# A change to a kernel

A Trainium2 kernel in raw Bass. Each change is traced through the code before it is run; then its result is given, and at the end why.

## The inputs

The reference program's inputs, by name, type and shape:

~~~text
x: float32 [8192, 64]
adj: float32 [8192, 8192]
L0_gnn_W: float32 [2, 128, 64]
L1_gnn_weight: float32 [64, 64]
L1_gnn_bias: float32 [64]
L2_gnn_u: float32 [8192, 64]
L3_gnn_W: float32 [64, 128]
~~~

## The kernel

This version passes the check below. Parts that the changes do not touch are left out, as marked.

~~~python
import concourse.bass as bass
from concourse import mybir
from contextlib import ExitStack
N = 8192
F = 64
P = 128
BLOCK = 512
NB = N // BLOCK
TPB = BLOCK // P
SQUARE = 32
QUARTERS = P // SQUARE
SQUARES = BLOCK // SQUARE
HALF = BLOCK // 2
NT = N // P
SWEEPS = 5
GROUP = 4
NGROUPS = NT // GROUP
RING = 8
HELD = 3
KEPT = (14, 15)
FILL_UP = {2: (8, 9, 10, 11, 12, 13), 4: (10, 11, 12, 13)}
FILLS = {2: (1, 1, 3), 4: (1, 0, 2)}
FILL_DOWN = (3, 4, 5, 6)
RETAINED = tuple((NB - 1, j) for j in range(HELD))
FILL_LAST = tuple((NB - 1, j) for j in (3, 4, NB - 1))
DEGREES_LATER = (0, 1, 2, 3, 4, 5, 6, 7, 8)
DEGREES_AT = 10
SHARE = 1.3
AHEAD = 6.0
EARLY_TOGETHER = 2
EPS = 1e-5
P_DROP = 0.1
WITH_OWN_OPERAND = (1, 2, 5)
CONSTS = 7
# ... lines 35 to 37 left out
        self.sweep = r // NB + 1
        at = r % NB
        upwards = self.sweep in (2, 4, 5)
        self.i = i = NB - 1 - at if upwards else at
        self.half = (self.sweep - 1) % 2
        self.own = self.sweep in WITH_OWN_OPERAND
        self.single = {1: [*range(i + 1, NB), i], 3: [] if i in FILL_DOWN else [i], 5: [*range(i, -1, -1)]}.get(self.sweep, [])
        self.double = {1: [*range(max(0, (i - 1) // 2 * 2 - 1), i)], 2: [*range(NB - 1, i, -1)], 3: [*range(i)], 4: [*range(NB - 1, i, -1)]}\
            .get(self.sweep, [])
ROWS = [Row(r) for r in range(SWEEPS * NB)]
ROW_OF = {(row.sweep, row.i): row for row in ROWS}
class Block:
    def __init__(self, number, row, j, kind, first, last):
        self.number, self.row, self.j, self.kind, self.first, self.last = number, row, j, kind, first, last
def make_plan():
    plan, count = [], [0]
    def blocks(row, js, kind, at=None):
        for n, j in enumerate(js):
            plan.extend((at or {}).get(n, []))
            plan.append(("block", Block(count[0], row, j, kind, n == 0, n == len(js) - 1)))
            count[0] += 1
        plan.extend((at or {}).get(len(js), []))
    def late(sweep, i, js):
        blocks(ROW_OF[sweep, i], js, "late")
        plan.append(("added", ROW_OF[sweep, i]))
    def early(i, js):
        blocks(ROW_OF[1, i], js, "early")
        plan.append(("added_both", ROW_OF[1, i]))
    def row_of(row, post_at, hoisted=False):
        n_single = 0 if hoisted else len(row.single)
        total = n_single + len(row.double)
        before = [("post", ROWS[row.r - 1])] if row.r % NB or row.sweep == SWEEPS else []
        if row.double:
            post_at = min(post_at, total - 1)
        at = {n: [] for n in range(total + 1)}
        if n_single == 0:
            at[0].append(("first", row))
        if row.own:
            at[min(1, n_single)].append(("turn", row))
        at[min(post_at, total)] += before
        if row.sweep == 4 and row.i == DEGREES_AT:
            at[min(2, total)].append(("degree", row))
        if n_single:
            at[n_single].insert(0, ("first", row))
        if row.double:
            at[total].append(("doubles", row))
            if n_single:
                blocks(row, row.single, "single", {n: at[n] for n in range(n_single)})
            blocks(row, row.double, "double", {n - n_single: at[n] for n in range(n_single, total + 1)})
        else:
            blocks(row, row.single, "single", at)
    def upwards(sweep, beyond):
        bottom, before = ROW_OF[sweep, NB - 1], ROW_OF[sweep - 1, NB - 1]
        fill = [*FILL_UP[sweep]]
        fills = FILLS[sweep]
        def fill_with(n):
            for _ in range(n):
                i = fill.pop()
                late(sweep, i, [i])
        plan.append(("post", before))
        late(sweep, NB - 2, [NB - 2])
        fill_with(fills[0])
        late(sweep, NB - 1, [NB - 1])
        if bottom.own:
            plan.append(("turn", bottom))
        plan.append(("first", bottom))
        fill_with(fills[1])
        plan.append(("post", bottom))
        fill_with(fills[2])
        for i in range(NB - 2, -1, -1):
            row = ROW_OF[sweep, i]
            if i >= NB - 3:
                plan.append(("first", row))
                if row.own:
                    plan.append(("turn", row))
                if i == NB - 3:
                    fill_with(len(fill))
                    plan.append(("post", ROWS[row.r - 1]))
                blocks(row, row.double, "double")
                plan.append(("doubles", row))
            else:
                row_of(row, 1)
            beyond(i)
    def downwards(row):
        if row.i >= 1 and row.i - 1 not in FILL_UP[row.sweep + 1] and row.i - 1 not in KEPT:
            late(row.sweep + 1, row.i - 1, [row.i - 1])
    waiting = []
    for row in ROWS[:NB]:
# ... lines 126 to 128 left out
        half = (len(below) + 1) // 2
        mine = below[:half] if row.i % 2 else below[half:]
        groups = waiting + [(k, columns) for k in mine]
        waiting = [groups.pop()] if row.i and row.i % 2 == 0 and len(groups) > 1 else []
        n_first = 1 if row.i % 2 else min(EARLY_TOGETHER, len(groups))
        clumps = [groups[:n_first]] if groups else []
# ... lines 135 to 159 left out
        downwards(row)
    upwards(2, lambda i: None)
    first, second, third = ROWS[2 * NB: 2 * NB + 3]
    fill = [*FILL_DOWN]
    blocks(second, second.single, "single")
    plan.append(("post", ROWS[2 * NB - 1]))
    for i in fill[:2]:
        late(3, i, [i])
    blocks(first, first.single, "single")
    plan.append(("first", first))
    late(3, fill[2], [fill[2]])
    plan.append(("post", first))
    plan.append(("first", second))
    blocks(third, third.single, "single")
    late(3, fill[3], [fill[3]])
    blocks(second, second.double, "double")
    plan.append(("doubles", second))
    downwards(second)
    row_of(third, 0, hoisted=True)
    downwards(third)
    for row in ROWS[2 * NB + 3: 3 * NB]:
        row_of(row, 1)
        downwards(row)
    open_blocks = {i: [*range(i, -1, -1)] for i in range(NB)}
    due = [AHEAD]
# ... lines 185 to 195 left out
    for row in ROWS[4 * NB:]:
        row.single = open_blocks[row.i]
# ... lines 198 to 207 left out
        blocks(row, row.single, "single", {min(1, len(row.single)): steps})
        plan.append(("first", row))
    for row in unposted:
        plan.append(("post", row))
    return plan
PLAN = make_plan()
BLOCKS = [block for what, block in PLAN if what == "block"]
ADDED = [row for what, row in PLAN if what in ("added", "added_both")]
DEGREE_BLOCKS = [
    b for b in BLOCKS
    if b.row.sweep == 1 and b.kind == "single" and (b.row.i not in DEGREES_LATER or b.j == b.row.i)
    or b.row.sweep == 2 and b.kind == "double" and b.row.i in DEGREES_LATER
    or b.row.sweep == 3 and b.kind == "double"]
DEGREE_GROUPS = len({b.row.r for b in DEGREE_BLOCKS})
PARTS = 3
def degree_part(row):
    return row.sweep - 1
class Load:
    def __init__(self, place, slot, turn, first):
        self.place, self.slot, self.turn, self.uses = place, slot, turn, [first]
def make_loads():
    loads, of, kept, held, retained, turns = [], [], {}, {}, {}, {}
# ... lines 230 to 237 left out
        elif (i, j) in retained:
# ... lines 239 to 260 left out
LOADS, LOAD_OF = make_loads()
def used(row, kind):
    return next(b.number for b in BLOCKS if b.row is row and b.kind == kind and b.last) + 1
def rows_with_doubles(r):
    return sum(bool(row.double) for row in ROWS[: r + 1])
def rows_with_first(r):
    return sum(bool(row.single or not row.double) for row in ROWS[: r + 1])
def rows_with_own(r):
    return sum(row.own for row in ROWS[: r + 1])
def added_to(row):
    return max([n + 1 for n, of in enumerate(ADDED) if of is row], default=0)
def kinds_with_banks():
    found, counts = [], {}
    for what, of in PLAN:
        kind = "added" if what == "added_both" else what
        if kind in ("added", "turn") or what == "degree":
            found.append((kind, counts.get(kind, 0)))
            counts[kind] = counts.get(kind, 0) + 1
    return found
SPARE_USES = kinds_with_banks()
def make_begun():
    begun, fresh, held_over, count = set(), set(), {}, 0
    for what, of in PLAN:
        if what in ("added", "added_both"):
            for sweep in (1, 2) if what == "added_both" else (of.sweep,):
                if (sweep, of.i) not in begun:
                    fresh.add(("added", count, sweep))
                begun.add((sweep, of.i))
            count += 1
        elif what == "doubles":
            if (of.sweep + 1, of.i) not in begun:
                fresh.add(("doubles", of.r, of.sweep + 1))
            begun.add((of.sweep + 1, of.i))
        elif what == "first":
            held_over[of.r] = (of.sweep, of.i) in begun
    return fresh, held_over
FRESH, HELD_OVER = make_begun()
def gnn_kernel(nc, adj, x, w_both, w_own, bias, u, identity, ones, out):
    f32 = mybir.dt.float32
    ALU = mybir.AluOpType
    ACT = mybir.ActivationFunctionType
    ctx = ExitStack()
    with ctx:
        def sb(name, shape):
            return ctx.enter_context(nc.sbuf_tensor(name, shape, f32))
        def bank(name):
            return ctx.enter_context(nc.psum_tensor(name, [P, BLOCK], f32))
        def sem(name):
            return ctx.enter_context(nc.semaphore(name))
# ... lines 310 to 313 left out
        partial = sb("partial", [P, NB, BLOCK])
# ... lines 315 to 318 left out
        fold_sb = sb("fold_sb", [P, P])
        lane = sb("lane", [P, SQUARE])
        stack = sb("stack", [P, 2, BLOCK])
# ... lines 322 to 335 left out
        rsd = sb("rsd", [P, GROUP])
        eps = sb("eps", [P, 1])
        double_acc = [bank(f"double_acc{i}") for i in range(2)]
        single_acc = [bank(f"single_acc{i}") for i in range(2)]
        natural = [bank(f"natural{i}") for i in range(2)]
        spare = [bank(f"spare{i}") for i in range(2)]
        places = {"ring": ring, "held": held, "kept": kept}
        loaded = {"ring": [sem(f"ring_loaded{i}") for i in range(RING)],
                  "held": [sem(f"held_loaded{i}") for i in range(HELD)],
                  "kept": [sem(f"kept_loaded{i}") for i in range(len(KEPT))]}
        x_loaded = [sem(f"x_loaded{i}") for i in range(NGROUPS)]
        consts_loaded = sem("consts_loaded")
        u_loaded = [sem(f"u_loaded{i}") for i in range(2)]
        out_stored = [sem(f"out_stored{i}") for i in range(2)]
        eps_set = sem("eps_set")
        blocks_used = sem("blocks_used")
# ... lines 352 to 361 left out
        first_taken = sem("first_taken")
        partial_added = sem("partial_added")
        added_taken = sem("added_taken")
        sums_ready = sem("sums_ready")
        natural_taken = sem("natural_taken")
        deg_taken = sem("deg_taken")
# ... lines 368 to 371 left out
        own_ready = sem("own_ready")
# ... lines 373 to 376 left out
        def data_of(b):
            load = LOAD_OF[b.number]
            return places[load.place][:, load.slot, :]
        def wait_loaded(wait_ge, b):
            load = LOAD_OF[b.number]
            wait_ge(loaded[load.place][load.slot], 16 * (load.turn + 1))
        def wait_saved(wait_ge, r):
            first = rows_with_doubles(min(r, NB - 1))
            if r < NB and first:
                wait_ge(partial_added, first)
            if r >= NB and rows_with_doubles(r) > first:
                wait_ge(partial_saved, rows_with_doubles(r) - first)
        def wait_partial(wait_ge, row):
            if row.sweep == 1:
                return
            before = ROW_OF[row.sweep - 1, row.i]
            if before.double:
                wait_saved(wait_ge, before.r)
        def wait_operand(wait_ge, sweep, j):
            if sweep == 1:
                wait_ge(first_ready, j * TPB // GROUP + 1)
            elif sweep == 2:
                wait_ge(tanh_ready, ROW_OF[1, j].r + 1)
            else:
                wait_ge(norm_ready, ROW_OF[sweep - 1, j].r + 1 - NB)
        def tiles(i):
            return slice(i * TPB, (i + 1) * TPB)
        def half_of(half):
            return slice(half * F, (half + 1) * F)
        def nodes_of(half):
            return slice(half * HALF, (half + 1) * HALF)
        block = ctx.enter_context(nc.Block())
        @block.sync
        def _(sp):
            last_in = {}
            for n, load in enumerate(LOADS):
                b = load.uses[0]
                if n < NGROUPS:
                    for g in ([0, 1] if n == 0 else [n + 1] if n + 1 < NGROUPS else []):
                        cut = slice(g * GROUP, (g + 1) * GROUP)
                        sp.dma_start(resid[:, cut, :], x[:, cut, :]).then_inc(x_loaded[g], 16)
                old = last_in.get((load.place, load.slot))
                if old:
                    sp.wait_ge(blocks_used, old.uses[-1].number + 1)
                    if old.uses[0] in DEGREE_BLOCKS:
                        sp.wait_ge(deg_added, DEGREE_BLOCKS.index(old.uses[0]) + 1)
                last_in[load.place, load.slot] = load
                sp.dma_start(places[load.place][:, load.slot, :], adj[b.row.i, b.j])\
                    .then_inc(loaded[load.place][load.slot], 16)
        @block.gpsimd
        def _(pool):
            pool.memset(w_stack[:, 2:4, :], 0.0).then_inc(weights_cleared, 1)
            pool.memset(deg_quarter[:, 1:], 0.0).then_inc(deg_cleared, 1)
            for row in ROWS:
                if row.sweep == 3:
                    pool.wait_ge(norm_ready, row.r - 1 - NB)
                    pool.dma_start(u_in[:, row.r % 2], u[:, tiles(row.i), :]).then_inc(u_loaded[row.r % 2], 16)
        @block.tensor
        def _(pe):
            waited = {}
            def wait_new(semaphore, value):
                if waited.get(semaphore.name, 0) < value:
                    waited[semaphore.name] = value
                    pe.wait_ge(semaphore, value)
            def tiles_of(b):
                return data_of(b).rearrange("p (t i) -> p t i", t=TPB)
            def one_product(b, acc):
                stream = tiles_of(b)
                for t in range(TPB):
                    for h in range(2):
                        last = nc.tensor.matmul(
                            acc[half_of(h), 0:HALF], operand[:, b.j * TPB + t, half_of(b.row.half)],
                            stream[:, t, nodes_of(h)], start=b.first and t == 0, stop=b.last and t == TPB - 1)
                return last
            def single(b):
                if b.first and b.row.r >= 2:
                    wait_new(first_taken, rows_with_first(b.row.r - 2))
                return one_product(b, single_acc[b.row.r % 2])
            uses = [0]
            def next_spare():
                n = uses[0]
                uses[0] += 1
                if n >= 2:
                    what, count = SPARE_USES[n - 2]
                    wait_new({"added": added_taken, "turn": own_ready, "degree": deg_taken}[what], count + 1)
                return spare[n % 2]
            def two_products(b, acc):
                stream = tiles_of(b)
                for t in range(TPB):
                    for half in range(2):
                        last = nc.tensor.matmul(
                            acc[half_of(half), :], operand[:, b.j * TPB + t, half_of(half)], stream[:, t, :],
                            start=b.first and t == 0, stop=b.last and t == TPB - 1)
                return last
            def double(b):
                if b.first and rows_with_doubles(b.row.r - 2):
                    wait_new(sums_ready, rows_with_doubles(b.row.r - 2))
                    wait_saved(wait_new, b.row.r - 2)
                return two_products(b, double_acc[b.row.r % 2])
            group_bank = [None]
            def early_or_late(b):
                if b.first:
                    group_bank[0] = next_spare()
                return (two_products if b.kind == "early" else one_product)(b, group_bank[0])
            def turn(row):
                wait_new(consts_loaded, 16 * CONSTS)
                if row.sweep == SWEEPS:
                    wait_new(own_scaled, row.r + 1 - (SWEEPS - 1) * NB)
                else:
                    wait_operand(wait_new, row.sweep, row.i)
                acc = next_spare()
                for k in range(2):
                    for h in range(2):
                        t = 2 * h + k
                        own = scaled[:, row.r % 2, t, :] if row.sweep == SWEEPS else operand[:, row.i * TPB + t, half_of(row.half)]
                        last = nc.tensor.matmul(acc[half_of(h), k * P:(k + 1) * P], own, ident[:, :], start=True, stop=True)
                last.then_inc(turned, 1)
            def post(row):
                if row.double:
                    wait_new(sums_ready, rows_with_doubles(row.r))
                else:
                    wait_new(first_taken, rows_with_first(row.r))
                wait_new(consts_loaded, 16 * CONSTS)
                if row.own:
                    wait_new(own_ready, rows_with_own(row.r))
                if row.r >= 2:
                    before = ROWS[row.r - 2]
                    if before.sweep <= 2:
                        wait_new(tanh_ready, before.r + 1)
                    else:
                        wait_new(natural_taken, before.r + 1 - 2 * NB)
                acc = natural[row.r % 2]
                for t in range(TPB):
                    for c in range(2):
                        nodes = slice(t * P + c * F, t * P + (c + 1) * F)
                        last = nc.tensor.matmul(acc[half_of(c), t * F:(t + 1) * F], stack[:, row.r % 2, nodes],
                                                w_stack[:, row.sweep - 1, :], start=True, stop=True)
                last.then_inc(posted, 1)
            def degrees():
                wait_new(fold_made, 1)
                wait_new(deg_cleared, 1)
                wait_new(deg_squared, DEGREE_GROUPS)
                acc = next_spare()
                for part in range(PARTS):
                    last = nc.tensor.matmul(acc[:, 0:NB * SQUARES], fold_sb[:, :],
                                            deg_quarter[:, part].rearrange("p i b -> p (i b)"), start=part == 0, stop=part == PARTS - 1)
                last.then_inc(deg_summed, 1)
            for what, of in PLAN:
                if what == "block":
                    wait_operand(wait_new, of.row.sweep, of.j)
                    if of.kind in ("double", "early"):
                        wait_operand(wait_new, of.row.sweep + 1, of.j)
                    wait_loaded(wait_new, of)
                    multiply = {"single": single, "double": double, "early": early_or_late, "late": early_or_late}
                    multiply[of.kind](of).then_inc(blocks_used, 1)
                elif what in ("turn", "post"):
                    {"turn": turn, "post": post}[what](of)
                elif what == "degree":
                    degrees()
        @block.scalar
        def _(act):
            deviations = [0]
            def deviation(n, slot):
                deviations[0] += 1
                act.wait_ge(var_ready, deviations[0])
                nc.scalar.activation(sd[:, slot, 0:n], moments[:, slot, 0:n, 1], ACT.Sqrt, bias=eps[:, 0:1]).then_inc(sd_ready, 1)
            def scale_own(row):
                wait_operand(act.wait_ge, row.sweep, row.i)
                act.wait_ge(deg_taken, 1)
                for t in range(TPB):
                    last = nc.scalar.activation(scaled[:, row.r % 2, t], operand[:, row.i * TPB + t, half_of(row.half)],
                                                ACT.Copy, scale=deg_plus[:, row.i, t:t + 1])
                last.then_inc(own_scaled, 1)
            act.wait_ge(eps_set, 1)
            for g in range(2):
                deviation(GROUP, g % 2)
            act.wait_ge(weights_cleared, 1)
            upper, lower = half_of(0), half_of(1)
            act.dma_start(w_stack[upper, 0:SWEEPS:2, :], w_both[upper, 0:SWEEPS:2, :]).then_inc(consts_loaded, 16)
            act.dma_start(w_stack[lower, 0, :], w_own[upper, 0, :]).then_inc(consts_loaded, 16)
            act.dma_start(w_stack[upper, 1, :], w_own[lower, 0, :]).then_inc(consts_loaded, 16)
            act.dma_start(w_stack[lower, 1:4:2, :], w_both[lower, 1:4:2, :]).then_inc(consts_loaded, 16)
            act.dma_start(w_stack[lower, 4, :], w_own[lower, 1, :]).then_inc(consts_loaded, 16)
            for to, of in ((bias_sb, bias), (ident, identity)):
                act.dma_start(to[:], of[:]).then_inc(consts_loaded, 16)
            for g in range(2, NGROUPS):
                deviation(GROUP, g % 2)
            for what, row in PLAN:
                if what == "block":
                    continue
                slot = row.r % 2
                if what == "doubles" and row.sweep > 1:
                    act.wait_ge(blocks_used, used(row, "double"))
                    other = half_of(1 - row.half)
                    nc.scalar.copy(partial[other, row.i, :], double_acc[slot][other, :]).then_inc(partial_saved, 1)
                elif what == "turn":
                    if row.r == (SWEEPS - 1) * NB:
                        scale_own(row)
                        scale_own(ROWS[row.r + 1])
                    act.wait_ge(turned, rows_with_own(row.r))
                    use = SPARE_USES.index(("turn", rows_with_own(row.r) - 1))
                    for h in range(2):
                        last = nc.scalar.copy(stack[half_of(1 - row.half), slot, nodes_of(h)], spare[use % 2][half_of(h), 0:HALF])
                    last.then_inc(own_ready, 1)
                    if row.sweep == SWEEPS and row.i >= 2:
                        scale_own(ROWS[row.r + 2])
                elif what == "post":
                    if row.sweep <= 2:
                        act.wait_ge(posted, row.r + 1)
                        got = natural[slot][:, 0:TPB * F].rearrange("p (t f) -> p t f", t=TPB)
                        to = operand[:, tiles(row.i), F:2 * F] if row.sweep == 1 else tanh_out[:, slot]
                        nc.scalar.activation(to, got, ACT.Tanh).then_inc(tanh_ready, 1)
                    if row.sweep in (2, 3, 4):
                        deviation(TPB, 0)
                    if row.sweep == SWEEPS:
                        act.wait_ge(natural_taken, row.r + 1 - 2 * NB)
                        act.dma_start(out[:, tiles(row.i), :], result[:, slot]).then_inc(out_stored[slot], 16)
            for s in out_stored:
                act.wait_ge(s, 16 * NB // 2)
        @block.vector
        def _(dve):
            steps = [0]
            def link(instruction):
                steps[0] += 1
                instruction.then_inc(step, 1)
                dve.wait_ge(step, steps[0])
            norms = [0]
            def variances(values, n, slot):
                for t in range(n):
                    last = nc.vector.bn_stats(stats[:, slot, t, :], values[:, t, :])
                link(last)
                for t in range(n):
                    last = nc.vector.bn_aggr(moments[:, slot, t, :], stats[:, slot, t, :])
                last.then_inc(var_ready, 1)
            def normalize(values, n, slot):
                norms[0] += 1
                dve.wait_ge(sd_ready, norms[0])
# ... lines 614 to 618 left out
            def first_variances(g):
                dve.wait_ge(x_loaded[g], 16)
                variances(resid[:, g * GROUP:(g + 1) * GROUP, :], GROUP, g % 2)
            def first_operand(g):
                if g + 1 < NGROUPS:
                    first_variances(g + 1)
                cut = slice(g * GROUP, (g + 1) * GROUP)
                normalize(resid[:, cut, :], GROUP, g % 2)
                nc.vector.tensor_scalar_max(operand[:, cut, 0:F], centred[:, :, :], 0.0).then_inc(first_ready, 1)
            def make_folding():
                dve.wait_ge(consts_loaded, 16 * CONSTS)
                link(nc.vector.reduce_sum(lane[:, :], ident[:, :].rearrange("p (q r) -> p r q", q=QUARTERS),
                                          axis=mybir.AxisListType.X))
                nc.vector.tensor_copy(fold_sb[:, :].rearrange("p (q r) -> p q r", q=QUARTERS),
                                      lane[:, :].unsqueeze(1).to_broadcast([P, QUARTERS, SQUARE])).then_inc(fold_made, 1)
            folds = [0]
            def add_degrees(n, b):
                acc, data = deg_part[:, :], data_of(b)
                fresh = n == 0 or DEGREE_BLOCKS[n - 1].row is not b.row
                if fresh and n:
                    dve.wait_ge(deg_squared, folds[0])
                wait_loaded(dve.wait_ge, b)
                if fresh:
                    nc.vector.tensor_tensor(acc, data[:, 0:2 * BLOCK], data[:, 2 * BLOCK:], ALU.add)\
                        .then_inc(deg_added, 1)
                else:
                    link(nc.vector.tensor_tensor(acc, acc, data[:, 0:2 * BLOCK], ALU.add))
                    nc.vector.tensor_tensor(acc, acc, data[:, 2 * BLOCK:], ALU.add).then_inc(deg_added, 1)
                dve.wait_ge(deg_added, n + 1)
                if n + 1 == len(DEGREE_BLOCKS) or DEGREE_BLOCKS[n + 1].row is not b.row:
                    folds[0] += 1
                    nc.vector.tensor_tensor(acc[:, 0:BLOCK], acc[:, 0:BLOCK], acc[:, BLOCK:], ALU.add)\
                        .then_inc(deg_folded, 1)
                    dve.wait_ge(deg_folded, folds[0])
                    nc.vector.transpose(acc[:, BLOCK:], acc[:, 0:BLOCK]).then_inc(deg_turned, 1)
                    dve.wait_ge(deg_turned, folds[0])
                    if folds[0] == 1:
                        dve.wait_ge(deg_cleared, 1)
                    nc.vector.reduce_sum(deg_quarter[:, degree_part(b.row), b.row.i, :],
                                         acc[:, BLOCK:].rearrange("p (b c) -> p b c", c=SQUARE),
                                         axis=mybir.AxisListType.X).then_inc(deg_squared, 1)
            def add_to(to, got, fresh):
                if fresh:
                    return nc.vector.tensor_copy(to, got)
                return nc.vector.tensor_tensor(to, got, to, ALU.add)
            def take_first(row):
# ... lines 665 to 669 left out
                if row.single:
                    dve.wait_ge(blocks_used, used(row, "single"))
                wait_partial(dve.wait_ge, row)
                if added_to(row):
                    dve.wait_ge(added_taken, added_to(row))
                if not row.single:
                    last = nc.vector.tensor_copy(stack[part, row.r % 2, :], partial[part, row.i, :])
                else:
                    got = single_acc[row.r % 2]
                    for h in range(2):
# ... lines 680 to 682 left out
                        else:
                            last = nc.vector.tensor_copy(to, got[half_of(h), 0:HALF])
                last.then_inc(first_taken, 1)
            def take_doubles(row):
                part, other = half_of(row.half), half_of(1 - row.half)
                got = double_acc[row.r % 2]
                if row.single:
                    dve.wait_ge(blocks_used, used(row, "double"))
                    dve.wait_ge(first_taken, rows_with_first(row.r))
                    before = stack[part, row.r % 2, :]
                else:
                    dve.wait_ge(posted, row.r - 1)
                    wait_partial(dve.wait_ge, row)
                    if added_to(row):
                        dve.wait_ge(added_taken, added_to(row))
                    dve.wait_ge(blocks_used, used(row, "double"))
                    before = partial[part, row.i, :]
                last = nc.vector.tensor_tensor(stack[part, row.r % 2, :], got[part, :], before, ALU.add)
                last.then_inc(sums_ready, 1)
                if row.sweep == 1:
                    add_to(partial[other, row.i, :], got[other, :], ("doubles", row.r, row.sweep + 1) in FRESH)\
                        .then_inc(partial_added, 1)
            def take_added(row, number, count):
                dve.wait_ge(blocks_used, number + 1)
                wait_partial(dve.wait_ge, row)
                if count:
                    dve.wait_ge(added_taken, count)
                got = spare[SPARE_USES.index(("added", count)) % 2]
                for h in range(2):
                    last = add_to(partial[half_of(row.half), row.i, nodes_of(h)], got[half_of(h), 0:HALF],
                                  ("added", count, row.sweep) in FRESH)
                last.then_inc(added_taken, 1)
            def take_both(row, number, count):
                dve.wait_ge(blocks_used, number + 1)
                if count:
                    dve.wait_ge(added_taken, count)
                got = spare[SPARE_USES.index(("added", count)) % 2]
                add_to(partial[:, row.i, :], got[:, :], ("added", count, 1) in FRESH).then_inc(added_taken, 1)
            def take_degrees():
                dve.wait_ge(deg_summed, 1)
                got = spare[SPARE_USES.index(("degree", 0)) % 2][:, 0:NB * SQUARES]\
                    .rearrange("p (i t q) -> p i t q", i=NB, q=QUARTERS)
                for q in range(QUARTERS):
                    part = slice(q * SQUARE, (q + 1) * SQUARE)
                    last = nc.vector.tensor_scalar_add(deg_plus[part], got[part, :, :, q], 1.0)
                last.then_inc(deg_taken, 1)
                dve.wait_ge(deg_taken, 1)
                link(nc.vector.reciprocal(rdeg[:, :], deg_plus[:, :, :].rearrange("p i t -> p (i t)")))
            def finish(row):
                slot, k = row.r % 2, row.r % NB
                got = natural[slot][:, 0:TPB * F].rearrange("p (t f) -> p t f", t=TPB)
                value = resid[:, tiles(row.i), :]
                if row.sweep == 2:
                    dve.wait_ge(tanh_ready, row.r + 1)
                    link(nc.vector.tensor_tensor(value, value, tanh_out[:, slot], ALU.add))
                if row.sweep == 3:
                    dve.wait_ge(u_loaded[slot], 16 * (k // 2 + 1))
                    dve.wait_ge(consts_loaded, 16 * CONSTS)
                    nc.vector.tensor_scalar(keep[:, :, :], u_in[:, slot], P_DROP, 1.0 / (1.0 - P_DROP),
                                            ALU.is_ge, ALU.mult)
                    with_bias = bias_sb[:, :].unsqueeze(1).to_broadcast([P, TPB, F])
                    link(nc.vector.tensor_tensor(value, value, with_bias, ALU.add))
                if row.sweep in (3, 4):
                    dve.wait_ge(posted, row.r + 1)
                    nc.vector.tensor_tensor(value, got, value, ALU.add).then_inc(natural_taken, 1)
                    dve.wait_ge(natural_taken, row.r + 1 - 2 * NB)
                if row.sweep in (2, 4):
                    variances(value, TPB, 0)
                    normalize(value, TPB, 0)
                    nc.vector.tensor_scalar_max(operand[:, tiles(row.i), 0:F], centred[:, 0:TPB, :], 0.0)\
                        .then_inc(norm_ready, 1)
                if row.sweep == 3:
                    variances(value, TPB, 0)
                    normalize(value, TPB, 0)
                    nc.vector.scalar_tensor_tensor(operand[:, tiles(row.i), F:2 * F], centred[:, 0:TPB, :], 0.0,
                                                   keep[:, :, :], ALU.max, ALU.mult).then_inc(norm_ready, 1)
                if row.sweep == SWEEPS:
                    dve.wait_ge(posted, row.r + 1)
                    if k >= 2:
                        dve.wait_ge(out_stored[slot], 16 * (k // 2))
                    for t in range(TPB):
                        at = row.i * TPB + t
                        last = nc.vector.scalar_tensor_tensor(result[:, slot, t], got[:, t, :], rdeg[:, at:at + 1],
                                                              value[:, t, :], ALU.mult, ALU.add)
                    last.then_inc(natural_taken, 1)
            nc.vector.memset(eps[:, :], EPS).then_inc(eps_set, 1)
            first_variances(0)
            for g in range(NGROUPS):
                first_operand(g)
            count = 0
            for what, of in PLAN:
                if what == "block":
                    number = of.number
                    if of in DEGREE_BLOCKS:
                        add_degrees(DEGREE_BLOCKS.index(of), of)
                elif what == "first":
                    take_first(of)
                    if of.r == 2 * NB:
                        make_folding()
                elif what == "doubles":
                    take_doubles(of)
                elif what == "added":
                    take_added(of, number, count)
                    count += 1
                elif what == "added_both":
                    take_both(of, number, count)
                    count += 1
                elif what == "post" and of.sweep > 1:
                    finish(of)
                elif what == "degree":
                    take_degrees()
def kernel(x, adj, L0_gnn_W, L1_gnn_weight, L1_gnn_bias, L2_gnn_u, L3_gnn_W):
    import numpy as np
    from concourse import bacc
    from concourse.bass_utils import run_bass_kernel_spmd
    def by_partition(a):
        return np.ascontiguousarray(np.asarray(a).reshape(NT, P, F).transpose(1, 0, 2))
    w0, w1 = np.asarray(L0_gnn_W)
    w3 = np.asarray(L3_gnn_W).T
    eye = np.eye(F, dtype=np.float32)
    both = [w0[:F], w1[:F], np.asarray(L1_gnn_weight), eye, w3[F:]]
    arrays = {
        "adj": np.ascontiguousarray(
            np.asarray(adj).reshape(NB, BLOCK, NB, TPB, P).transpose(0, 2, 4, 3, 1)
        ).reshape(NB, NB, P, TPB * BLOCK),
        "x": by_partition(x),
        "w_both": np.ascontiguousarray(np.stack([np.concatenate([w, w]) for w in both], axis=1)),
        "w_own": np.ascontiguousarray(np.stack([np.concatenate([w0[F:], w1[F:]]), np.concatenate([w3[:F], w3[:F]])], axis=1)),
        "bias": np.ascontiguousarray(np.broadcast_to(np.asarray(L1_gnn_bias), (P, F))),
        "u": by_partition(L2_gnn_u),
        "identity": np.eye(P, dtype=np.float32),
        "ones": np.ones((P, 1), np.float32),
    }
    nc = bacc.Bacc("TRN2", target_bir_lowering=False, num_devices=1)
    aps = {name: nc.dram_tensor("in_" + name, a.shape, mybir.dt.float32, kind="ExternalInput").ap()
           for name, a in arrays.items()}
    aps["out"] = nc.dram_tensor("out_rows", (P, NT, F), mybir.dt.float32, kind="ExternalOutput").ap()
    gnn_kernel(nc, **aps)
    got = run_bass_kernel_spmd(nc, [{"in_" + name: a for name, a in arrays.items()}], core_ids=[0])
    rows = got.results[0]["out_rows"]
    return np.ascontiguousarray(np.asarray(rows).transpose(1, 0, 2)).reshape(N, F)
~~~

## The check

Each version is built for the chip and then run in the instruction-level simulator with its race detector on. The run must end, and the outputs must be finite and agree with the reference within bounds. A version can fail by a data race, a semaphore race, a deadlock, NaN or inf, wrong values, a read of memory that it has not written, or a refusal by the build. The simulator fills memory that was never written with NaN and refuses most reads of bytes that still belong to an earlier tile.

## Change 1, to the kernel above

~~~diff
--- before.py
+++ after.py
@@ -18,13 +18,14 @@
 RING = 8
 HELD = 3
 KEPT = (14, 15)
-FILL_UP = {2: (8, 9, 10, 11, 12, 13), 4: (10, 11, 12, 13)}
-FILLS = {2: (1, 1, 3), 4: (1, 0, 2)}
-FILL_DOWN = (3, 4, 5, 6)
+FILL_UP = {2: (6, 7, 8, 9, 10, 11, 12, 13), 4: (7, 8, 9, 10, 11, 12, 13)}
+FILLS = {2: (1, 1, 3, 1, 1, 1), 4: (3, 1, 2, 1, 0, 0)}
+FILL_DOWN = (3, 4, 5, 6, 7, 8, 9)
 RETAINED = tuple((NB - 1, j) for j in range(HELD))
 FILL_LAST = tuple((NB - 1, j) for j in (3, 4, NB - 1))
 DEGREES_LATER = (0, 1, 2, 3, 4, 5, 6, 7, 8)
 DEGREES_AT = 10
+DEGREES_BELOW_EARLY = (1, 2)
 SHARE = 1.3
 AHEAD = 6.0
 EARLY_TOGETHER = 2
@@ -54,15 +55,19 @@
     def blocks(row, js, kind, at=None):
         for n, j in enumerate(js):
             plan.extend((at or {}).get(n, []))
-            plan.append(("block", Block(count[0], row, j, kind, n == 0, n == len(js) - 1)))
+            whole = {"single": row.single, "double": row.double}.get(kind, js)
+            plan.append(("block", Block(count[0], row, j, kind, j == whole[0], j == whole[-1])))
             count[0] += 1
         plan.extend((at or {}).get(len(js), []))
-    def late(sweep, i, js):
+    def late(sweep, i, js, taken=True):
         blocks(ROW_OF[sweep, i], js, "late")
-        plan.append(("added", ROW_OF[sweep, i]))
+        taking = ("added", plan[-1][1])
+        if taken:
+            plan.append(taking)
+        return taking
     def early(i, js):
         blocks(ROW_OF[1, i], js, "early")
-        plan.append(("added_both", ROW_OF[1, i]))
+        plan.append(("added_both", plan[-1][1]))
     def row_of(row, post_at, hoisted=False):
         n_single = 0 if hoisted else len(row.single)
         total = n_single + len(row.double)
@@ -90,30 +95,40 @@
         bottom, before = ROW_OF[sweep, NB - 1], ROW_OF[sweep - 1, NB - 1]
         fill = [*FILL_UP[sweep]]
         fills = FILLS[sweep]
-        def fill_with(n):
+        def fill_with(n, taken=True):
+            takings = []
             for _ in range(n):
                 i = fill.pop()
-                late(sweep, i, [i])
+                takings.append(late(sweep, i, [i], taken))
+            return takings
+        taking = late(sweep, NB - 2, [NB - 2], False)
         plan.append(("post", before))
-        late(sweep, NB - 2, [NB - 2])
-        fill_with(fills[0])
+        plan.append(taking)
+        takings = fill_with(fills[0], False)
+        plan.extend(takings[:1])
         late(sweep, NB - 1, [NB - 1])
         if bottom.own:
             plan.append(("turn", bottom))
         plan.append(("first", bottom))
+        plan.extend(takings[1:])
         fill_with(fills[1])
         plan.append(("post", bottom))
         fill_with(fills[2])
         for i in range(NB - 2, -1, -1):
             row = ROW_OF[sweep, i]
-            if i >= NB - 3:
+            if i >= NB - 4:
                 plan.append(("first", row))
                 if row.own:
                     plan.append(("turn", row))
-                if i == NB - 3:
-                    fill_with(len(fill))
+                if i < NB - 2 and fills[NB - i]:
+                    takings = fill_with(fills[NB - i], False)
                     plan.append(("post", ROWS[row.r - 1]))
-                blocks(row, row.double, "double")
+                    plan.extend(takings)
+                    if i == NB - 3:
+                        fill_with(fills[NB - i + 1])
+                    blocks(row, row.double, "double")
+                else:
+                    blocks(row, row.double, "double", {1: [("post", ROWS[row.r - 1])] if i < NB - 2 else []})
                 plan.append(("doubles", row))
             else:
                 row_of(row, 1)
@@ -163,19 +178,26 @@
     fill = [*FILL_DOWN]
     blocks(second, second.single, "single")
     plan.append(("post", ROWS[2 * NB - 1]))
-    for i in fill[:2]:
-        late(3, i, [i])
+    takings = [late(3, i, [i], False) for i in fill[:3]]
+    plan.extend(takings[:2])
     blocks(first, first.single, "single")
     plan.append(("first", first))
-    late(3, fill[2], [fill[2]])
+    plan.extend(takings[2:])
+    late(3, fill[3], [fill[3]])
     plan.append(("post", first))
     plan.append(("first", second))
     blocks(third, third.single, "single")
-    late(3, fill[3], [fill[3]])
+    for i in fill[4:6]:
+        late(3, i, [i])
     blocks(second, second.double, "double")
     plan.append(("doubles", second))
     downwards(second)
-    row_of(third, 0, hoisted=True)
+    plan.append(("first", third))
+    plan.append(("post", second))
+    blocks(third, third.double[:1], "double")
+    late(3, fill[6], [fill[6]])
+    blocks(third, third.double[1:], "double")
+    plan.append(("doubles", third))
     downwards(third)
     for row in ROWS[2 * NB + 3: 3 * NB]:
         row_of(row, 1)
@@ -212,12 +234,13 @@
     return plan
 PLAN = make_plan()
 BLOCKS = [block for what, block in PLAN if what == "block"]
-ADDED = [row for what, row in PLAN if what in ("added", "added_both")]
+ADDED = [last for what, last in PLAN if what in ("added", "added_both")]
 DEGREE_BLOCKS = [
     b for b in BLOCKS
     if b.row.sweep == 1 and b.kind == "single" and (b.row.i not in DEGREES_LATER or b.j == b.row.i)
+    or b.row.sweep == 1 and b.kind == "double" and b.row.i in DEGREES_BELOW_EARLY
     or b.row.sweep == 2 and b.kind == "double" and b.row.i in DEGREES_LATER
-    or b.row.sweep == 3 and b.kind == "double"]
+    or b.row.sweep == 3 and b.kind == "double" and b.row.i not in DEGREES_BELOW_EARLY]
 DEGREE_GROUPS = len({b.row.r for b in DEGREE_BLOCKS})
 PARTS = 3
 def degree_part(row):
@@ -268,24 +291,40 @@
 def rows_with_own(r):
     return sum(row.own for row in ROWS[: r + 1])
 def added_to(row):
-    return max([n + 1 for n, of in enumerate(ADDED) if of is row], default=0)
-def kinds_with_banks():
-    found, counts = [], {}
-    for what, of in PLAN:
-        kind = "added" if what == "added_both" else what
-        if kind in ("added", "turn") or what == "degree":
-            found.append((kind, counts.get(kind, 0)))
-            counts[kind] = counts.get(kind, 0) + 1
-    return found
-SPARE_USES = kinds_with_banks()
+    return max([n + 1 for n, last in enumerate(ADDED) if last.row is row], default=0)
+NARROW_PLACES = [("spare", 0, 0), ("spare", 1, 0), ("single_acc", 0, 1), ("single_acc", 1, 1), ("spare", 0, 1), ("spare", 1, 1)]
+WIDE_PLACES = [[("spare", n, 0), ("spare", n, 1)] for n in range(2)]
+def make_places():
+    place_of, before, last, first = {}, {}, {}, None
+    for n, (what, of) in enumerate(PLAN):
+        if what == "block" and of.kind in ("early", "late"):
+            first = of if of.first else first
+            if not of.last:
+                continue
+            use = ("added", of)
+        elif what == "turn" or what == "degree":
+            use = (what, of)
+        else:
+            continue
+        choices = WIDE_PLACES if what == "block" and of.kind == "early" else [[place] for place in NARROW_PLACES]
+        halves = min(choices, key=lambda halves: max(last.get(half, (-1,))[0] for half in halves))
+        key = first.number if use[0] == "added" else (what, of.r)
+        place_of[key] = halves[0]
+        if use[0] == "added":
+            place_of["taken", of.number] = halves[0]
+        before[key] = [last[half][1] for half in halves if half in last]
+        for half in halves:
+            last[half] = (n, use)
+    return place_of, before
+PLACE_OF, USED_BEFORE = make_places()
 def make_begun():
     begun, fresh, held_over, count = set(), set(), {}, 0
     for what, of in PLAN:
         if what in ("added", "added_both"):
-            for sweep in (1, 2) if what == "added_both" else (of.sweep,):
-                if (sweep, of.i) not in begun:
+            for sweep in (1, 2) if what == "added_both" else (of.row.sweep,):
+                if (sweep, of.row.i) not in begun:
                     fresh.add(("added", count, sweep))
-                begun.add((sweep, of.i))
+                begun.add((sweep, of.row.i))
             count += 1
         elif what == "doubles":
             if (of.sweep + 1, of.i) not in begun:
@@ -339,6 +378,10 @@
         single_acc = [bank(f"single_acc{i}") for i in range(2)]
         natural = [bank(f"natural{i}") for i in range(2)]
         spare = [bank(f"spare{i}") for i in range(2)]
+        banks = {"spare": spare, "single_acc": single_acc}
+        def half_bank(key):
+            name, n, half = PLACE_OF[key]
+            return banks[name][n][:, half * HALF:(half + 1) * HALF]
         places = {"ring": ring, "held": held, "kept": kept}
         loaded = {"ring": [sem(f"ring_loaded{i}") for i in range(RING)],
                   "held": [sem(f"held_loaded{i}") for i in range(HELD)],
@@ -452,14 +495,14 @@
                 if b.first and b.row.r >= 2:
                     wait_new(first_taken, rows_with_first(b.row.r - 2))
                 return one_product(b, single_acc[b.row.r % 2])
-            uses = [0]
-            def next_spare():
-                n = uses[0]
-                uses[0] += 1
-                if n >= 2:
-                    what, count = SPARE_USES[n - 2]
-                    wait_new({"added": added_taken, "turn": own_ready, "degree": deg_taken}[what], count + 1)
-                return spare[n % 2]
+            def wait_place(key):
+                for what, of in USED_BEFORE[key]:
+                    if what == "added":
+                        wait_new(added_taken, ADDED.index(of) + 1)
+                    elif what == "turn":
+                        wait_new(own_ready, rows_with_own(of.r))
+                    else:
+                        wait_new(deg_taken, 1)
             def two_products(b, acc):
                 stream = tiles_of(b)
                 for t in range(TPB):
@@ -476,7 +519,11 @@
             group_bank = [None]
             def early_or_late(b):
                 if b.first:
-                    group_bank[0] = next_spare()
+                    wait_place(b.number)
+                    if b.kind == "early":
+                        group_bank[0] = spare[PLACE_OF[b.number][1]]
+                    else:
+                        group_bank[0] = half_bank(b.number)
                 return (two_products if b.kind == "early" else one_product)(b, group_bank[0])
             def turn(row):
                 wait_new(consts_loaded, 16 * CONSTS)
@@ -484,7 +531,8 @@
                     wait_new(own_scaled, row.r + 1 - (SWEEPS - 1) * NB)
                 else:
                     wait_operand(wait_new, row.sweep, row.i)
-                acc = next_spare()
+                wait_place(("turn", row.r))
+                acc = half_bank(("turn", row.r))
                 for k in range(2):
                     for h in range(2):
                         t = 2 * h + k
@@ -512,13 +560,14 @@
                         last = nc.tensor.matmul(acc[half_of(c), t * F:(t + 1) * F], stack[:, row.r % 2, nodes],
                                                 w_stack[:, row.sweep - 1, :], start=True, stop=True)
                 last.then_inc(posted, 1)
-            def degrees():
+            def degrees(row):
                 wait_new(fold_made, 1)
                 wait_new(deg_cleared, 1)
                 wait_new(deg_squared, DEGREE_GROUPS)
-                acc = next_spare()
+                wait_place(("degree", row.r))
+                acc = half_bank(("degree", row.r))
                 for part in range(PARTS):
-                    last = nc.tensor.matmul(acc[:, 0:NB * SQUARES], fold_sb[:, :],
+                    last = nc.tensor.matmul(acc, fold_sb[:, :],
                                             deg_quarter[:, part].rearrange("p i b -> p (i b)"), start=part == 0, stop=part == PARTS - 1)
                 last.then_inc(deg_summed, 1)
             for what, of in PLAN:
@@ -532,7 +581,7 @@
                 elif what in ("turn", "post"):
                     {"turn": turn, "post": post}[what](of)
                 elif what == "degree":
-                    degrees()
+                    degrees(of)
         @block.scalar
         def _(act):
             deviations = [0]
@@ -562,7 +611,7 @@
             for g in range(2, NGROUPS):
                 deviation(GROUP, g % 2)
             for what, row in PLAN:
-                if what == "block":
+                if what in ("block", "added", "added_both"):
                     continue
                 slot = row.r % 2
                 if what == "doubles" and row.sweep > 1:
@@ -574,9 +623,9 @@
                         scale_own(row)
                         scale_own(ROWS[row.r + 1])
                     act.wait_ge(turned, rows_with_own(row.r))
-                    use = SPARE_USES.index(("turn", rows_with_own(row.r) - 1))
+                    got = half_bank(("turn", row.r))
                     for h in range(2):
-                        last = nc.scalar.copy(stack[half_of(1 - row.half), slot, nodes_of(h)], spare[use % 2][half_of(h), 0:HALF])
+                        last = nc.scalar.copy(stack[half_of(1 - row.half), slot, nodes_of(h)], got[half_of(h), :])
                     last.then_inc(own_ready, 1)
                     if row.sweep == SWEEPS and row.i >= 2:
                         scale_own(ROWS[row.r + 2])
@@ -702,25 +751,26 @@
                 if row.sweep == 1:
                     add_to(partial[other, row.i, :], got[other, :], ("doubles", row.r, row.sweep + 1) in FRESH)\
                         .then_inc(partial_added, 1)
-            def take_added(row, number, count):
-                dve.wait_ge(blocks_used, number + 1)
+            def take_added(last, count):
+                row = last.row
+                dve.wait_ge(blocks_used, last.number + 1)
                 wait_partial(dve.wait_ge, row)
                 if count:
                     dve.wait_ge(added_taken, count)
-                got = spare[SPARE_USES.index(("added", count)) % 2]
+                got = half_bank(("taken", last.number))
                 for h in range(2):
-                    last = add_to(partial[half_of(row.half), row.i, nodes_of(h)], got[half_of(h), 0:HALF],
-                                  ("added", count, row.sweep) in FRESH)
-                last.then_inc(added_taken, 1)
-            def take_both(row, number, count):
-                dve.wait_ge(blocks_used, number + 1)
+                    adding = add_to(partial[half_of(row.half), row.i, nodes_of(h)], got[half_of(h), :],
+                                    ("added", count, row.sweep) in FRESH)
+                adding.then_inc(added_taken, 1)
+            def take_both(last, count):
+                dve.wait_ge(blocks_used, last.number + 1)
                 if count:
                     dve.wait_ge(added_taken, count)
-                got = spare[SPARE_USES.index(("added", count)) % 2]
-                add_to(partial[:, row.i, :], got[:, :], ("added", count, 1) in FRESH).then_inc(added_taken, 1)
-            def take_degrees():
+                got = spare[PLACE_OF["taken", last.number][1]]
+                add_to(partial[:, last.row.i, :], got[:, :], ("added", count, 1) in FRESH).then_inc(added_taken, 1)
+            def take_degrees(row):
                 dve.wait_ge(deg_summed, 1)
-                got = spare[SPARE_USES.index(("degree", 0)) % 2][:, 0:NB * SQUARES]\
+                got = half_bank(("degree", row.r))\
                     .rearrange("p (i t q) -> p i t q", i=NB, q=QUARTERS)
                 for q in range(QUARTERS):
                     part = slice(q * SQUARE, (q + 1) * SQUARE)
@@ -772,7 +822,6 @@
             count = 0
             for what, of in PLAN:
                 if what == "block":
-                    number = of.number
                     if of in DEGREE_BLOCKS:
                         add_degrees(DEGREE_BLOCKS.index(of), of)
                 elif what == "first":
@@ -782,15 +831,15 @@
                 elif what == "doubles":
                     take_doubles(of)
                 elif what == "added":
-                    take_added(of, number, count)
+                    take_added(of, count)
                     count += 1
                 elif what == "added_both":
-                    take_both(of, number, count)
+                    take_both(of, count)
                     count += 1
                 elif what == "post" and of.sweep > 1:
                     finish(of)
                 elif what == "degree":
-                    take_degrees()
+                    take_degrees(of)
 def kernel(x, adj, L0_gnn_W, L1_gnn_weight, L1_gnn_bias, L2_gnn_u, L3_gnn_W):
     import numpy as np
     from concourse import bacc
~~~

### Trace

1. Hunks in order.
- `FILL_UP`, `FILLS`, `FILL_DOWN`: more late blocks fill the sweep changes.
- `DEGREES_BELOW_EARLY`: the degrees of rows 1 and 2 move.
- `blocks`: `first`/`last` now come from the whole list.
- `late`, `early`: plan entries carry the last Block, and a taking can be placed later.
- `upwards`, sweep 3 opening: new order, with `third.double` cut by a late block.
- `ADDED`, `make_places`, `PLACE_OF`, `USED_BEFORE`: six half banks of 256 columns, four in `spare` and two in the upper halves of `single_acc`.
- PE, ACT and DVE code: half-bank views, and waits on `added_taken`, `own_ready` and `deg_taken` by previous use.

2. Do the fills come out even? Sweep 2 has 8 rows. It uses `fills[0..2]` = 1+1+3, then at i=13 `fills[3]`=1 and `fills[NB - i + 1]`=`fills[4]`=1, then at i=12 `fills[4]`=1. The total is 8. Sweep 4 uses 3+1+2, then `fills[3]`=1, then `fills[4]`=0, a total of 7 for 7 rows. At i=12 of sweep 4 the else branch posts the row before after one double. Every post appears once, and no pop meets an empty list.

3. Is `first` right for split lists? `third.double` is [0, 1]. The cut gives block j=0 with first true, then late 9, then j=1 with last true. `used(row, "double")` finds j=1. The double lives in `double_acc[0]`, and the late block goes to another bank, so its start flag leaves that bank's bits alone. For late blocks `whole` is `js`, as before. The sweep 5 rows set `row.single` before the printed `blocks` call.

4. Do the degrees stay whole? Row 1 in sweep 1 has double [0], row 2 has [0, 1]; both lists cover everything below the diagonal. The row 1 single with j==1 is its last single, and the double follows, so the group remains one run of one row, with `degree_part` 0. Part 2 for rows 1 and 2 is no longer reduced into, but `pool.memset(deg_quarter[:, 1:], 0.0)` wrote it and PE waits `deg_cleared`. `DEGREE_GROUPS` counts distinct rows and drops accordingly. Early blocks are not degree blocks. Consistent.

5. Shapes: `NB * SQUARES` = 16*16 = 256 = `HALF`, so the degree product fits a half bank. Turn writes columns 0:256 of its view. A late block writes `acc[half_of(h), 0:HALF]` of a 256-wide view. An early block takes `spare[n]` whole, with both halves in `before`. No operand crosses a bank.

6. Deadlock? PE waits for the taking of the same half's last use. At most three takings are deferred in a printed place (`fill[:3]`, `fills[0]`=3), and six narrow places stand between reuses under the least-recent rule. `ADDED.index(of) + 1` is the DVE's count in plan order. ACT skips "added" entries, so a Block never reaches `row.r`. No printed cycle appears.

7. Byte overlap between a single group and the upper half? `single_acc` is written by `single` at columns 0:256 only; the new uses take 256:512. `take_first` reads `got[half_of(h), 0:HALF]`. The bytes are disjoint, so a byte-level race is absent.

8. Written bits. The Trainium skill's PSUM page states that a matmul with `first_mm` clears the bits of the whole 2 KiB bank in the quadrants it writes, and a group left open there then overwrites its partial sum without an error. So the question is whether a start lands in the upper half of `single_acc[n]` while a single group is open in its lower half. Late groups sit between closed groups in the printed openings: `second.single` and `third.single` have one block each in sweep 3. Turns differ: one may stand between single blocks, and its matmuls, all with `start=True`, together write both partition halves, all four quadrants.

9. Which place does that turn get? `make_places` picks by `last` alone; neither `row.r % 2` nor an open single group enters. First trips in sweep 1: turn of row 0 takes ("spare",0,0). If turn of row 1 precedes the early groups of column 0, which need `tanh_ready` of row 0 and so its post, it takes ("spare",1,0). The early groups then refresh all four spare halves. Turn of row 2 finds ("single_acc",0,1) unused and first in the list. Row 2's singles [3..15, 2] are in `single_acc[2 % 2]` = `single_acc[0]`. If that turn stands after block (2,3), the bits of columns 0:256 are cleared, and block (2,4) overwrites the sum of (2,3) instead of adding. The next turns alternate 1, 0, 1 with the row parity, so the clash repeats.

10. Correction on certainty: the sweep 1 loop's placement of turns and clumps is partly left out. If an early group precedes turn 1, turn 1 takes `single_acc[0]`, turn 2 takes `single_acc[1]`, and the parity is the harmless one. Nothing printed forces this.

11. Sweep 5: `blocks(row, row.single, "single", {min(1, len(row.single)): steps})` puts steps after the first single block, with the group open when more than one block remains. Turns alone cycle through six places. `steps` and `some_of_sweep_5` are left out, so the phase is not settled here.

12. Bank collisions: PE may write the upper half of `single_acc[n]` or `spare[n]` while DVE reads the lower half, for `wait_place` waits only on the same half. The same PSUM page says two engines on one bank and quadrant at once collide even in disjoint columns. Whether the run flags such a conflict without byte overlap is not shown.

13. Weighing: plan, counts, degrees and shapes close. What stays open is the sharing of `single_acc` banks: a start in the upper half erases the bits of an open lower half, and `make_places` has no line against it. On a chip it would show as finite sums lacking whole blocks. An unordered same-bank access ranks next. The likeliest forecast is wrong values; a pass would need favourable parity in both sweeps 1 and 5.

Verdict before the run: it gives wrong values (chance of passing: 37 in 100).

### Result

The version failed with a data race.

~~~text
PsumBankConflict: PSUM bank conflict (core 0): DVE READ(single_acc0) and the earlier PE WRITE(single_acc0) both use PSUM bank 2, partitions 0-31, and nothing orders them: the earlier instruction is PE instruction #347 and engine DVE is only synchronized with PE instructions through #336.
Prior Instruction I-2316 :  PE Matmult out=[dt.float32@single_acc0_set:[[512, 64], [1, 256]]] in=[dt.float32@ring_set+12800:[[16384, 128], [1, 256]], dt.float32@operand_set+2176:[[8192, 128], [1, 64]]] start_tensor_calc=False stop_tensor_calc=False tile_size=(128, 64) tile_position=(0, 0) 
Current Instruction I-11354 : DVE TensorCopy wait:S[added_taken]>=7 out=[dt.float32@partial_set+524288:[[8192, 64], [1, 256]]] in=[dt.float32@single_acc0_set+256:[[512, 64], [1, 256]]] 
~~~

## Trying a fix

Step 12 of the trace found this. In `single_acc0`, PE #347 wrote columns 0:256 from operand block j=4, while the `TensorCopy` behind `added_taken>=7` reads columns 256:512; DVE knows PE only through #336. Step 8's start inside an open single group needs the same care.

~~~diff
--- before.py
+++ after.py
@@ -296,5 +296,5 @@
 WIDE_PLACES = [[("spare", n, 0), ("spare", n, 1)] for n in range(2)]
 def make_places():
-    place_of, before, last, first = {}, {}, {}, None
+    place_of, before, last, first, opened = {}, {}, {}, None, set()
     for n, (what, of) in enumerate(PLAN):
         if what == "block" and of.kind in ("early", "late"):
@@ -306,6 +306,9 @@
             use = (what, of)
         else:
+            if what == "block" and of.kind == "single":
+                (opened.discard if of.last else opened.add)(("single_acc", of.row.r % 2))
             continue
-        choices = WIDE_PLACES if what == "block" and of.kind == "early" else [[place] for place in NARROW_PLACES]
+        choices = WIDE_PLACES if what == "block" and of.kind == "early" else \
+            [[place] for place in NARROW_PLACES if place[:2] not in opened]
         halves = min(choices, key=lambda halves: max(last.get(half, (-1,))[0] for half in halves))
         key = first.number if use[0] == "added" else (what, of.r)
@@ -318,4 +321,26 @@
     return place_of, before
 PLACE_OF, USED_BEFORE = make_places()
+def make_order():
+    order, latest, group = {}, {}, None
+    for what, of in PLAN:
+        if what == "block" and of.kind == "single":
+            used_bank, engines = ("single_acc", of.row.r % 2), ["pe"]
+        elif what == "block" and of.kind in ("early", "late"):
+            group = PLACE_OF[of.number][:2] if of.first else group
+            used_bank, engines = group, ["pe"]
+        elif what in ("turn", "degree"):
+            used_bank, engines = PLACE_OF[what, of.r][:2], ["pe", "act" if what == "turn" else "dve"]
+        elif what == "first" and of.single:
+            used_bank, engines = ("single_acc", of.r % 2), ["dve"]
+        elif what in ("added", "added_both"):
+            used_bank, engines = PLACE_OF["taken", of.number][:2], ["dve"]
+        else:
+            continue
+        seen = latest.setdefault(used_bank, {})
+        for engine in engines:
+            order[engine, what, of] = [(other, *event) for other, event in seen.items() if other != engine]
+            seen[engine] = (what, of)
+    return order
+ORDER = make_order()
 def make_begun():
     begun, fresh, held_over, count = set(), set(), {}, 0
@@ -443,4 +468,16 @@
             else:
                 wait_ge(norm_ready, ROW_OF[sweep - 1, j].r + 1 - NB)
+        def wait_order(wait_ge, engine, what, of):
+            for other, kind, last in ORDER.get((engine, what, of), []):
+                if kind == "block":
+                    wait_ge(blocks_used, last.number + 1)
+                elif kind in ("added", "added_both"):
+                    wait_ge(added_taken, ADDED.index(last) + 1)
+                elif kind == "first":
+                    wait_ge(first_taken, rows_with_first(last.r))
+                elif kind == "turn":
+                    wait_ge(turned if other == "pe" else own_ready, rows_with_own(last.r))
+                else:
+                    wait_ge(deg_summed if other == "pe" else deg_taken, 1)
         def tiles(i):
             return slice(i * TPB, (i + 1) * TPB)
@@ -572,4 +609,5 @@
                 last.then_inc(deg_summed, 1)
             for what, of in PLAN:
+                wait_order(wait_new, "pe", what, of)
                 if what == "block":
                     wait_operand(wait_new, of.row.sweep, of.j)
@@ -624,4 +662,5 @@
                         scale_own(ROWS[row.r + 1])
                     act.wait_ge(turned, rows_with_own(row.r))
+                    wait_order(act.wait_ge, "act", what, row)
                     got = half_bank(("turn", row.r))
                     for h in range(2):
@@ -822,4 +861,5 @@
             count = 0
             for what, of in PLAN:
+                wait_order(dve.wait_ge, "dve", what, of)
                 if what == "block":
                     if of in DEGREE_BLOCKS:
~~~

Each access to a shared bank now waits for the other engines' plan-earlier accesses to either half, so PE, DVE and ACT are ordered in both directions. Every new wait points backwards in the plan, and ACT's comes after `scale_own`, so no cycle should arise. Excluding open single groups protects the partial sums and leaves at least four narrow places. Left-out sweep 5 steps, loads and degree uses may still hide a second fault, but passing looks likelier. Chance of passing: 76 in 100.

The patched version passed the check.

The pass bears out the bank-wide cure in the simulator; the patched version was not run on a chip. `ORDER` gives up overlap between a taking and products in the other half, but keeps the six half banks, new fills and deferred takings. "Step 12 of the trace found this" holds only with the halves swapped: there PE writes the upper half. The `opened` hunk was not tested alone.

## Why change 1 failed

The Trainium skill's PSUM page decides it: two engines on one bank and quadrant collide even in disjoint columns. Before the change late groups used whole `spare` banks, whose reuse was waited for, so `single` needed only its `first_taken` wait. A chip could be harmed: where the accesses overlap in time, it raises `PSUM_COLLISION` and the read mostly gets wrong data.

The trace in hindsight. Step 12 met the hazard, with the halves swapped, and left it: "Whether the run flags such a conflict without byte overlap is not shown". The page that the step cites settles the chip, and the run flagged disjoint columns. Step 7 closed on "The bytes are disjoint", which is true but the wrong unit: the rule counts banks and quadrants. Step 13 then ranked the conflict second.

Step 9's favoured phase does not fit. By the printed chooser the late block, likely that of sweep 2's row 0, gets the never-used upper half of `single_acc[0]`. The next narrow use, likely row 2's turn, then gets `single_acc[1]`, which is harmless for that row. Step 9 left this late group out of its count of places; with late groups between the turns, their places do not simply alternate, and later rows are not settled here. Step 10's harmless case leaves out the same group: were turn 1 in `single_acc[0]`, the late block that `downwards` puts before row 2 would take `single_acc[1]`, so turn 2 would not. Nor does the message's count fit: eleven matmuls separate its two PE numbers, eight of block j = 3 and three of j = 4, which leaves no room for a turn's four if only matmuls are numbered. Step 11 leaves the phase of sweep 5 open, and nothing here settles it.

Wrong sums from cleared bits were never shown by a run. The patched version keeps narrow uses out of a `single_acc` bank while its single group is open, so its pass does not tell whether the failing version would have met them.

To carry over. When a change splits a PSUM bank between two users by columns, check every wait per bank and quadrant rather than per half: any two engines' accesses to the same bank and quadrant, reads included, need an order between them even when one uses the lower half of the columns and the other the upper.
